# A change to a kernel

A Trainium2 kernel in raw Bass. Each change is traced through the code before it is run; then its result is given, and at the end why.

## The inputs

From the reference program:

~~~python
kernel_name = 'mk_gnn_resnorm_d1_gnn_r8_5285e3'
~~~

The reference program's inputs, by name, type and shape:

~~~text
x: float32 [6250, 128]
src: int32 [200000]
dst: int32 [200000]
L0_gnn_W1: float32 [128, 128]
L0_gnn_b1: float32 [128]
L0_gnn_g1: float32 [128]
L0_gnn_bt1: float32 [128]
L0_gnn_We1: float32 [256, 128]
L0_gnn_be1: float32 [128]
L0_gnn_We2: float32 [128, 1]
L0_gnn_be2: float32 [1]
L0_gnn_Wn1: float32 [128, 128]
L0_gnn_bn1: float32 [128]
L0_gnn_Wn2: float32 [128, 1]
L0_gnn_bn2: float32 [1]
L0_gnn_Wg: float32 [256, 128]
L0_gnn_bg: float32 [128]
L0_gnn_g2: float32 [128]
L0_gnn_bt2: float32 [128]
~~~

## The kernel

This version passes the check below. Parts that the changes do not touch are left out, as marked.

~~~python
import concourse.bass as bass
from concourse import mybir
from contextlib import ExitStack
def gnn_layer(nc, x, src, dst, W1, b1, g1, bt1, We1, be1, We2, be2, Wg, bg, g2, bt2, out):
    f32, bf16, i32, u32 = mybir.dt.float32, mybir.dt.bfloat16, mybir.dt.int32, mybir.dt.uint32
    ALU, ACT, AX = mybir.AluOpType, mybir.ActivationFunctionType, mybir.AxisListType.X
    ds = bass.ds
    P = 128
    EPS = 1e-5
    N, D = x.shape
    E = src.shape[0]
    BLOCKS = -(-N // P)
    LAST = N - (BLOCKS - 1) * P
    STEP = 7
    STEPS = BLOCKS // STEP
    assert D == P and STEPS * STEP == BLOCKS and 96 < LAST < P
    BIG = P * BLOCKS - 1
    W = STEP * D
# ... lines 19 to 25 stand in the diff
    RW = 2048
    RT, RG = RW // P, RW // GE
    ROWS = GROUPS * GE // RW
    FULL = E // RW
    REST = E - FULL * RW
    assert ROWS * RW == GROUPS * GE and 96 < ROWS <= P and FULL == ROWS - 1 and REST
    STAGED = HALF * TILES
# ... lines 33 to 38 stand in the diff
    with ctx:
        def sb(name, shape, dt=f32):
            return ctx.enter_context(nc.sbuf_tensor(name, shape, dt))
        def sem(name):
            return ctx.enter_context(nc.semaphore(name))
        table = nc.dram_tensor("node_table", [BLOCKS * P, 2 * D], f32)
        b_table = nc.dram_tensor("b_table", [NODES, 3 * D], bf16)
        first_dram = nc.dram_tensor("first_dram", [1, GROUPS], f32)
        x_all = sb("x_all", [P, BLOCKS, D])
        h_all = sb("h_all", [P, BLOCKS, D])
        hT_all = sb("hT_all", [P, BLOCKS * P])
        aggrT = sb("aggrT", [P, NODES])
        a_all = aggrT[:, 0:BLOCKS * D].rearrange("p (b f) -> p b f", f=D)
        src_idx = sb("src_idx", [P, EDGE_TILES + SLOTS * TILES], i32)
        dst_in = sb("dst_in", [P, EDGE_TILES])
        region = sb("region", [P, SLOTS * TILES * 2 * D])
        src_rows = region[0:ROWS, 0:RW].bitcast(i32)
        dst_rows = region[0:ROWS, RW:2 * RW].bitcast(i32)
# ... lines 57 to 62 stand in the diff
        onehotT = sb("onehotT", [P, 2, TILES, P], bf16)
        weighted = sb("weighted", [P, 2, TILES, P])
        score = sb("score", [P, 2, TILES])
# ... lines 66 to 79 stand in the diff
        shifts = sb("shifts", [P, BLOCKS + 1])
        eps = sb("eps", [P, 1])
# ... lines 82 to 89 stand in the diff
        first_int = sb("first_int", [P, RG], i32)
        span_int = sb("span_int", [P, RG], i32)
        first_row = sb("first_row", [1, LAG + GROUPS + B_AHEAD], i32)
        more_row = sb("more_row", [1, GROUPS], i32)
        most_more = sb("most_more", [1, 1], i32)
# ... lines 95 to 105 stand in the diff
        iota = psum[:, 6 * BANK:6 * BANK + P]
        x_in = [sem(f"x_in{i}") for i in range(STEPS)]
        x_ready = sem("x_ready")
        src_loaded = sem("src_loaded")
        dst_loaded = sem("dst_loaded")
        params_in = sem("params_in")
        pads_set = sem("pads_set")
# ... lines 113 to 115 left out
        src_cast = sem("src_cast")
        dst_cast = sem("dst_cast")
        cols_T = sem("cols_T")
        cols_out = sem("cols_out")
        extremes_set = sem("extremes_set")
        first_set = sem("first_set")
        span_set = sem("span_set")
# ... lines 123 to 126 left out
        local_set = sem("local_set")
        xT_psum = sem("xT_psum")
        xT_set = sem("xT_set")
        pre_psum = sem("pre_psum")
        pre_set = sem("pre_set")
        stats_set = sem("stats_set")
# ... lines 133 to 158 stand in the diff
        gathered = [sem(f"gathered{i}") for i in range(SLOTS)]
        b_loaded = [sem(f"b_loaded{i}") for i in range(WINDOWS)]
        groups_ready = sem("groups_ready")
# ... lines 162 to 170 left out
        weighted_set = sem("weighted_set")
        sum_psum = sem("sum_psum")
        aggr_set = sem("aggr_set")
# ... lines 174 to 195 stand in the diff
            return t.rearrange("p (b f) -> p b f", f=D)
        def ring_a(slot):
            return ring[:, slot * TILES:(slot + 1) * TILES, 0:D]
        def counts(eng, r):
            held = {k: eng.snap(r * SLOTS + (k + LEAD), min_val=1, max_val=GROUPS + LEAD) for k in range(-4, SLOTS)}
# ... lines 201 to 230 left out
        def add_sums(eng, i, first):
            return eng.tensor_tensor(aggrT[:, ds(first, P)], aggrT[:, ds(first, P)], ps_sum[i], ALU.add)
        block = ctx.enter_context(nc.Block())
        @block.sync
        def _(sp):
            x_blocks = x[0:(BLOCKS - 1) * P, :].rearrange("(b p) f -> p b f", p=P)
            for i in range(STEPS):
# ... lines 238 to 244 stand in the diff
                sp.sem_inc(x_ready, 1)
            sp.wait_ge(first_set, 2)
            sp.dma_start(first_row[0:1, LAG:LAG + GROUPS], first_int[0:ROWS, :]).then_inc(rows_in, 16)
            sp.dma_start(first_dram[0:1, :].rearrange("o (p g) -> (o p) g", g=RG), least[0:ROWS, :]).then_inc(bc_moved, 16)
            sp.wait_ge(span_set, 1)
            sp.dma_start(more_row[0:1, :], span_int[0:ROWS, :]).then_inc(rows_in, 16)
# ... lines 251 to 265 stand in the diff
            for i in range(STEPS):
                sp.wait_ge(lo_set, i + 1)
                sp.dma_start(b_tab[:, i * STEP:(i + 1) * STEP], b_parts[:, i % 2]).then_inc(b_stored[i % 2], 16)
            def load_window(group, window):
                first = sp.value_load(first_row[0:1, ds(group + LAG, 1)], min_val=0, max_val=BIG)
                sp.dma_start(b_window[:, window, :, :], b_table[ds(first, P), :].rearrange("p (k f) -> p k f", k=3)).then_inc(b_loaded[window], 16)
# ... lines 272 to 278 left out
            with sp.Fori(0, ROUNDS) as r:
                at = counts(sp, r)
                for k in range(SLOTS):
                    sp.wait_ge(gathered[k], (r + 1) * (16 * TILES))
                    sp.sem_inc(groups_ready, 1)
                    if k % HALF == HALF - 1:
# ... lines 285 to 291 stand in the diff
            for half in range(2):
                sp.wait_ge(idx_staged[half], 16 * (ROUNDS + 1))
            for j in range(WINDOWS):
                sp.wait_ge(b_loaded[j], 16 * (GROUPS // WINDOWS + (j < B_AHEAD)))
            sp.wait_ge(more_set, 1)
            any_more = sp.value_load(most_more[0:1, 0:1], min_val=0, max_val=BLOCKS)
            with sp.If(any_more > 0):
                sp.wait_ge(edges_done, 1)
                done = sp.alloc_register("sp_done")
                sp.reg_mov(done, 1)
                sp.sem_inc(more["aggr"], 1)
                with sp.Fori(0, GROUPS) as g:
                    n = sp.snap(done, min_val=1, max_val=GROUPS * BLOCKS)
                    sp.wait_ge(more["aggr"], n)
                    sp.dma_start(idx_stage[:, 0, 0:TILES], src_idx[:, ds(g * TILES, TILES)]).then_inc(more["staged"], 16)
                    first = sp.value_load(first_row[0:1, ds(g + LAG, 1)], min_val=0, max_val=BIG)
# ... lines 308 to 315 left out
            with sp.Fori(0, STEPS - 1) as i:
                sp.wait_ge(out_set, i + 1)
                sp.dma_start(steps(out_blocks, i), steps(h_all, i)).then_inc(stored, 16)
            sp.wait_ge(out_set, STEPS)
            sp.dma_start(out_blocks[:, (STEPS - 1) * STEP:BLOCKS - 1, :], h_all[:, (STEPS - 1) * STEP:BLOCKS - 1, :]).then_inc(stored, 16)
            sp.dma_start(out[(BLOCKS - 1) * P:N, :], h_all[0:LAST, BLOCKS - 1, :]).then_inc(stored, 16)
            sp.wait_ge(stored, 16 * (STEPS + 1))
        @block.gpsimd
        def _(pool):
            pool.memset(src_idx[:, EDGE_TILES:], 0).then_inc(consts_set, 1)
            pool.memset(ident[:, :], 0.0).then_inc(consts_zeroed, 1)
            pool.memset(eps[:, :], EPS).then_inc(consts_set, 1)
            pool.iota(iota_sb[:, :], pattern=[[1, P]], base=0, channel_multiplier=0,
                      allow_small_or_imprecise_dtypes=True).then_inc(consts_set, 1)
            pool.iota(shifts[:, :], pattern=[[P, BLOCKS + 1]], base=0, channel_multiplier=0,
                      allow_small_or_imprecise_dtypes=True).then_inc(consts_set, 1)
            pool.wait_ge(consts_zeroed, 1)
            pool.affine_select(out=ident[:, :], in_=ident[:, :], compare_op=ALU.not_equal, fill=1.0,
                               base=0, pattern=[[-1, P]], channel_multiplier=1).then_inc(consts_set, 1)
# ... lines 335 to 344 stand in the diff
                    if k % HALF == 0:
                        pool.wait_ge(idx_staged[half], (r + 1) * 16)
                    pool.wait_ge(slots_free, r * SLOTS + (k + 1))
                    pool.sem_inc(pool_turn, 1)
                    for t in range(TILES):
                        pool.indirect_dma_start(
                            out=ring[:, k * TILES + t, :], out_offset=None, in_=table[:, :],
# ... lines 352 to 355 left out
            with pool.If(any_more > 0):
                with pool.Fori(0, GROUPS) as g:
                    pool.wait_ge(more["staged"], (g + 1) * 16)
                    pool.sem_inc(pool_turn, 1)
                    for t in range(TILES):
                        pool.indirect_dma_start(
# ... lines 362 to 367 stand in the diff
            act.dma_start(b1_bc[:, :], b1.rearrange("(o f) -> o f", o=1).to_broadcast([P, D])).then_inc(first_params_in, 16)
            act.wait_ge(pads_set, 2)
# ... lines 370 to 377 stand in the diff
            act.dma_start(wg_sb[:, :, :], Wg.rearrange("(c k) f -> k c f", c=2)).then_inc(params_in, 16)
# ... lines 379 to 421 stand in the diff
            act.sem_inc(weighted_set, LEAD - 2)
            def weigh_group(at, k):
                act.wait_ge(score_set, at(k))
                sigmoid_score(act, k % 2).then_inc(weight_set, 1)
                act.wait_ge(weight_set, at(k))
                act.wait_ge(sum_psum, at(k - 2))
                weigh(act, k % 2, k % 4).then_inc(weighted_set, 1)
            with act.Fori(0, ROUNDS) as r:
                at = counts(act, r)
                for k in range(SLOTS):
                    act.wait_ge(onehotT_psum, at(k))
                    act.wait_ge(z_psum, at(k - 2))
                    act.activation(onehotT[:, k % 2], ps_onehotT[k % 2], ACT.Copy).then_inc(onehotT_set, 1)
# ... lines 435 to 438 left out
            with act.If(any_more > 0):
                done = act.alloc_register("act_done")
                act.reg_mov(done, 1)
                with act.Fori(0, GROUPS) as g:
                    last = act.value_load(last_window[0:1, ds(g, 1)], min_val=2, max_val=BLOCKS)
                    with act.Fori(1, last) as w:
                        n = act.snap(done, min_val=1, max_val=GROUPS * BLOCKS)
                        act.wait_ge(more["onehotT_psum"], n)
                        act.activation(onehotT[:, 0], ps_onehotT[0], ACT.Copy).then_inc(more["onehotT"], 1)
                        act.wait_ge(more["score"], n)
                        sigmoid_score(act, 0).then_inc(more["weight"], 1)
                        act.wait_ge(more["weight"], n)
# ... lines 451 to 519 stand in the diff
            pe.wait_ge(edge_ready, 1)
            def sum_group(at, k):
                pe.wait_ge(weighted_set, at(k))
                pe.wait_ge(aggr_set, at(k - 2))
                sum_rows(pe, k % 2, k % SLOTS).then_inc(sum_psum, 1)
            with pe.Fori(0, ROUNDS) as r:
                at = counts(pe, r)
                loaded = [pe.snap((r * 2 + j + 1) * 16, min_val=16, max_val=32 * ROUNDS) for j in range(2)]
                for k in range(SLOTS):
                    pe.wait_ge(onehot_set, at(k))
                    pe.wait_ge(onehotT_set, at(k - 2))
                    transpose_onehot(pe, k % 4, k % 2).then_inc(onehotT_psum, 1)
                    sum_group(at, k - 2)
                    pe.wait_ge(score_set, at(k - 2))
                    pe.wait_ge(b_loaded[k % WINDOWS], loaded[k // WINDOWS])
                    pe.wait_ge(onehotT_set, at(k))
# ... lines 536 to 540 left out
            with pe.If(any_more > 0):
                done = pe.alloc_register("pe_done")
                pe.reg_mov(done, 1)
                with pe.Fori(0, GROUPS) as g:
                    last = pe.value_load(last_window[0:1, ds(g, 1)], min_val=2, max_val=BLOCKS)
                    with pe.Fori(1, last) as w:
                        n = pe.snap(done, min_val=1, max_val=GROUPS * BLOCKS)
                        pe.wait_ge(more["onehot"], n)
                        transpose_onehot(pe, 0, 0).then_inc(more["onehotT_psum"], 1)
                        pe.wait_ge(more["onehotT"], n)
                        pe.wait_ge(more["b_loaded"], n * 16)
                        spread_b(pe, 0, 0).then_inc(more["z_psum"], 1)
# ... lines 553 to 653 stand in the diff
                dve.wait_ge(z_psum, at(k))
                add_a(dve, k % 2, k % SLOTS).then_inc(z_added, 1)
                dve.wait_ge(z_added, at(k))
                score_edges(dve, k % 2).then_inc(score_set, 1)
            def add_group(at, k, group):
                first = dve.value_load(first_row[0:1, ds(group + LAG, 1)], min_val=0, max_val=BIG)
                dve.wait_ge(sum_psum, at(k))
                dve.wait_ge(aggr_set, at(k - 1))
                add_sums(dve, k % 2, first).then_inc(aggr_set, 1)
            with dve.Fori(0, ROUNDS) as r:
                at = counts(dve, r)
                for k in range(SLOTS):
                    dve.wait_ge(weighted_set, at(k - 4))
                    spread_onehot(dve, dst_in[:, ds(r * (SLOTS * TILES) + k * TILES, TILES)], onehot[:, k % 4]).then_inc(onehot_set, 1)
# ... lines 668 to 676 left out
            with dve.If(any_more > 0):
                done = dve.alloc_register("dve_done")
                dve.reg_mov(done, 1)
                with dve.Fori(0, GROUPS) as g:
                    first = dve.value_load(first_row[0:1, ds(g + LAG, 1)], min_val=0, max_val=BIG)
                    last = dve.value_load(last_window[0:1, ds(g, 1)], min_val=2, max_val=BLOCKS)
                    with dve.Fori(1, last) as w:
                        n = dve.snap(done, min_val=1, max_val=GROUPS * BLOCKS)
                        dve.tensor_scalar(shifted[:, :], dst_in[:, ds(g * TILES, TILES)], shifts[:, ds(w, 1)], None, ALU.subtract).then_inc(more["shifted"], 1)
# ... lines 686 to 688 left out
                        dve.wait_ge(more["gathered"], (g + 1) * (16 * TILES))
# ... lines 690 to 692 left out
                        dve.wait_ge(more["sum_psum"], n)
                        at_node = dve.snap((first + w * P).with_bounds(min_val=0, max_val=BIG + P))
                        add_sums(dve, 0, at_node).then_inc(more["aggr"], 1)
# ... lines 696 to 733 stand in the diff
    import numpy as _np
    import concourse.bacc as _bacc
# ... lines 736 to 747 left out
~~~

## The check

Each version is built for the chip and then run in the instruction-level simulator with its race detector on. The run must end, and the outputs must be finite and agree with the reference within bounds. A version can fail by a data race, a semaphore race, a deadlock, NaN or inf, wrong values, a read of memory that it has not written, or a refusal by the build. The simulator fills memory that was never written with NaN and refuses most reads of bytes that still belong to an earlier tile. The race detector takes semaphore waits and drains, with what follows from them, as order. Queue order serves between TensorE's matmuls and transposes, except in the row-tile case below; on another engine it does not order a compute instruction's write after an earlier compute instruction's read, whatever the distance. It also counts as data races, when nothing orders them, two engines on one PSUM bank and 32-partition quadrant, reads included; two matmuls from different row tiles of one tiling mode into one bank and quadrant; and two Pool instructions in which different Q7 cores both read or both write the same 16 partitions, the cores being counted from each operand's start partition. A wait on an engine's compute instruction covers its earlier compute instructions. Most reads of SBUF or PSUM bytes last written under another tensor's name are refused, padding included.

## Change 1, to the kernel above

~~~diff
--- before.py
+++ after.py
@@ -19,7 +19,7 @@
     TILES = 4
     SLOTS = 8
     HALF = SLOTS // 2
-    AHEAD = 4
+    AHEAD = 6
     GE = TILES * P
     GROUPS = -(-E // (GE * SLOTS)) * SLOTS
     ROUNDS = GROUPS // SLOTS
@@ -33,6 +33,7 @@
     EDGE_TILES = GROUPS * TILES
     WINDOWS = 4
     B_AHEAD = 3
+    SPLIT = 5
     LAG = 2
     NODES = (BLOCKS + 2) * P
     ctx = ExitStack()
@@ -57,6 +58,7 @@
         src_rows_f = region[0:ROWS, 2 * RW:3 * RW]
         dst_rows_f = region[0:ROWS, 3 * RW:4 * RW]
         ring = region[:, :].rearrange("p (t f) -> p t f", f=2 * D)
+        gates = region[:, 0:BLOCKS * P]
         idx_stage = sb("idx_stage", [P, 2, STAGED], i32)
         b_window = sb("b_window", [P, WINDOWS, 3, D], bf16)
         onehot = sb("onehot", [P, 4, TILES, P], bf16)
@@ -66,14 +68,14 @@
         weight = sb("weight", [P, 2, TILES])
         relu_dot = sb("relu_dot", [P, 2, TILES, D], bf16)
         shifted = sb("shifted", [P, TILES])
-        tmp = sb("tmp", [P, W])
+        xT = sb("xT", [P, 2, W])
         b_f = sb("b_f", [P, 2, W])
         b_parts = sb("b_parts", [P, 2, STEP, 3, D], bf16)
-        gate = sb("gate", [P, W])
         stats = sb("stats", [P, 2, STEP, 6])
         mv = sb("mv", [P, BLOCKS, 2])
         sd = sb("sd", [P, BLOCKS])
         rstd = sb("rstd", [P, BLOCKS])
+        shift = sb("shift", [P, BLOCKS])
         ident = sb("ident", [P, P])
         ident_bf = sb("ident_bf", [P, P], bf16)
         iota_sb = sb("iota_sb", [P, P])
@@ -82,8 +84,8 @@
         w1_sb = sb("w1_sb", [P, D])
         we1_sb = sb("we1_sb", [P, 2 * D])
         wg_sb = sb("wg_sb", [P, 2, D])
-        b1_bc, g1_bc, bt1_bc, be1_bc, we2_bc, bg_bc, g2_bc, bt2_bc = (
-            sb(n, [P, D]) for n in ("b1_bc", "g1_bc", "bt1_bc", "be1_bc", "we2_bc", "bg_bc", "g2_bc", "bt2_bc"))
+        b1_bc, be1_bc, we2_bc, g2_bc, bt2_bc = (sb(n, [P, D]) for n in ("b1_bc", "be1_bc", "we2_bc", "g2_bc", "bt2_bc"))
+        g1_col, bt1_col, bg_col = (sb(n, [P, 1]) for n in ("g1_col", "bt1_col", "bg_col"))
         be2_bc = sb("be2_bc", [P, 1])
         least = sb("least", [P, RG])
         greatest = sb("greatest", [P, RG])
@@ -95,11 +97,11 @@
         last_window = sb("last_window", [1, GROUPS], i32)
         first_bc = sb("first_bc", [P, GROUPS])
         psum = ctx.enter_context(nc.psum_tensor("psum", [P, 4096], f32))
-        ps_x = psum[:, 0:W]
-        ps_h = psum[:, 1024:1024 + W]
-        ps_a = psum[:, 2048:2048 + W]
-        ps_b = psum[:, 3072:3072 + W]
         BANK = 512
+        ps_pair = [psum[:, 2 * i * BANK:2 * i * BANK + W] for i in range(4)]
+        ps_x, ps_pre, ps_a, ps_h = ps_pair
+        ps_b = [ps_pair[3], ps_pair[2]]
+        ps_gate, ps_mix = ps_pair[0:2], ps_pair[2:4]
         ps_onehotT = [psum[:, i * BANK:(i + 1) * BANK].bitcast(bf16)[:, 0:GE].rearrange("p (t n) -> p t n", n=P) for i in range(2)]
         ps_z = [psum[:, (2 + i) * BANK:(3 + i) * BANK].rearrange("p (t f) -> p t f", f=D) for i in range(2)]
         ps_sum = [psum[:, (4 + i) * BANK:(4 + i) * BANK + P] for i in range(2)]
@@ -133,26 +135,27 @@
         mv_set = sem("mv_set")
         sd_set = sem("sd_set")
         rstd_set = sem("rstd_set")
-        centred = sem("centred")
+        shift_set = sem("shift_set")
         normed = sem("normed")
+        normedT_psum = sem("normedT_psum")
+        hT_set = sem("hT_set")
+        h_psum = sem("h_psum")
         h_set = sem("h_set")
-        hT_psum = sem("hT_psum")
-        hT_set = sem("hT_set")
         a_psum = sem("a_psum")
+        a_set = sem("a_set")
         b_psum = sem("b_psum")
-        a_set = sem("a_set")
-        b_set = sem("b_set")
         table_stored = sem("table_stored")
         hi_set = sem("hi_set")
         rest1_set = sem("rest1_set")
         mid_set = sem("mid_set")
         lo_set = sem("lo_set")
+        aggr_begun = sem("aggr_begun")
+        wsum_set = sem("wsum_set")
         edge_ready = sem("edge_ready")
         edges_done = sem("edges_done")
         all_done = sem("all_done")
         b_padded = sem("b_padded")
         b_stored = [sem(f"b_stored{i}") for i in range(2)]
-        aggr_psum = sem("aggr_psum")
         first_params_in = sem("first_params_in")
         xb_set = sem("xb_set")
         idx_staged = [sem(f"idx_staged{i}") for i in range(2)]
@@ -174,22 +177,32 @@
         more = {n: sem("more_" + n) for n in ("staged", "gathered", "b_loaded", "shifted", "onehot", "onehotT_psum", "onehotT",
                                               "z_psum", "z_added", "score", "weight", "weighted", "sum_psum", "aggr")}
         gate_psum = sem("gate_psum")
-        gate_in = sem("gate_in")
         gate_set = sem("gate_set")
-        diff_set = sem("diff_set")
         gated = sem("gated")
+        gated_psum = sem("gated_psum")
         mixed = sem("mixed")
         mv2_set = sem("mv2_set")
         sd2_set = sem("sd2_set")
+        shift2_set = sem("shift2_set")
+        normed2 = sem("normed2")
+        scaled2 = sem("scaled2")
         y_set = sem("y_set")
         mv3_set = sem("mv3_set")
         sd3_set = sem("sd3_set")
+        shift3_set = sem("shift3_set")
         out_set = sem("out_set")
         stored = sem("stored")
         LEAD = 5
         PARAMS = 10
         def steps(t, i):
             return t[:, ds(i * STEP, STEP)]
+        def at_step(t, i):
+            return t[:, i * STEP:(i + 1) * STEP]
+        def columns(t, i):
+            return t[:, i * W:(i + 1) * W]
+        def list_columns(n):
+            q = n % 4
+            return psum[:, BANK * q:BANK * q + 4 * ROWS].rearrange("q (j p) -> q j p", j=4)
         def step_bc(v):
             return v[:, :].unsqueeze(1).to_broadcast([P, STEP, D])
         def grid(t):
@@ -238,7 +251,7 @@
                 n = STEP if i < STEPS - 1 else STEP - 1
                 sp.dma_start(x_all[:, i * STEP:i * STEP + n, :],
                              x_blocks[:, i * STEP:i * STEP + n, :]).then_inc(x_in[i], 16)
-            sp.wait_ge(pads_set, 5)
+            sp.wait_ge(pads_set, 4)
             sp.dma_start(x_all[0:LAST, BLOCKS - 1, :], x[(BLOCKS - 1) * P:N, :]).then_inc(x_in[STEPS - 1], 16)
             for i in range(STEPS):
                 sp.wait_ge(x_in[i], 16 if i < STEPS - 1 else 32)
@@ -251,15 +264,19 @@
             sp.wait_ge(bc_moved, 16)
             sp.dma_start(first_bc[:, :], first_dram[0:1, :].to_broadcast([P, GROUPS])).then_inc(bc_in, 16)
             tab = table[:, :].rearrange("(b p) f -> p b f", p=P)
-            with sp.Fori(0, STEPS) as i:
+            def store_table(i):
                 sp.wait_ge(h_set, i + 1)
                 sp.dma_start(steps(tab, i)[:, :, D:2 * D], steps(h_all, i)).then_inc(table_stored, 16)
                 sp.wait_ge(a_set, i + 1)
                 sp.dma_start(steps(tab, i)[:, :, 0:D], steps(a_all, i)).then_inc(table_stored, 16)
-            sp.wait_ge(cols_out, 8)
+            with sp.Fori(0, STEPS - 1) as i:
+                store_table(i)
+            sp.wait_ge(cols_out, 4)
             for half in range(2):
                 sp.dma_start(idx_stage[:, half, :], src_idx[:, half * STAGED:(half + 1) * STAGED]).then_inc(idx_staged[half], 16)
             sp.sem_inc(slots_free, AHEAD)
+            store_table(STEPS - 1)
+            sp.wait_ge(pads_set, 5)
             for i in range(2):
                 sp.dma_start(b_table[(BLOCKS + i) * P:(BLOCKS + i + 1) * P, :].rearrange("p (k f) -> p k f", k=3), onehot[:, i, 0:3, :]).then_inc(b_padded, 16)
             b_tab = b_table[0:BLOCKS * P, :].rearrange("(b p) (k f) -> p b k f", p=P, k=3)
@@ -285,7 +302,7 @@
                         half = k // HALF
                         sp.dma_start(idx_stage[:, half, :],
                                      src_idx[:, ds((r + 1) * (SLOTS * TILES) + half * STAGED, STAGED)]).then_inc(idx_staged[half], 16)
-                    sp.wait_ge(sum_psum, at(k - AHEAD))
+                    sp.wait_ge(sum_psum, at(k + AHEAD - SLOTS))
                     sp.sem_inc(slots_free, 1)
                     sp.wait_ge(z_psum, at(k - 1))
                     load_window(r * SLOTS + (k + B_AHEAD), (k + B_AHEAD) % WINDOWS)
@@ -335,10 +352,11 @@
             pool.wait_ge(src_loaded, 32)
             pool.tensor_copy(src_rows_f, src_rows).then_inc(src_cast, 1)
             pool.wait_ge(params_in, 16 * PARAMS)
-            pool.wait_ge(xT_psum, STEPS)
             with pool.Fori(0, STEPS) as i:
+                pool.wait_ge(xT_psum, i + 1)
                 pool.tensor_tensor(steps(x_all, i), steps(x_all, i), step_bc(bt2_bc), ALU.add).then_inc(xb_set, 1)
             pool.wait_ge(table_stored, 32 * STEPS)
+            pool.wait_ge(cols_T, 8)
             with pool.Fori(0, ROUNDS) as r:
                 for k in range(SLOTS):
                     half, c = k // HALF, (k % HALF) * TILES
@@ -362,6 +380,9 @@
                             out=ring[:, t, :], out_offset=None, in_=table[:, :],
                             in_offset=bass.IndirectOffsetOnAxis(ap=idx_stage[:, 0, t:t + 1].bitcast(u32), axis=0),
                         ).then_inc(more["gathered"], 16)
+            with pool.Fori(0, STEPS) as i:
+                pool.wait_ge(scaled2, i + 1)
+                pool.tensor_tensor(steps(h_all, i), steps(h_all, i), steps(x_all, i), ALU.add).then_inc(y_set, 1)
         @block.scalar
         def _(act):
             act.dma_start(w1_sb[:, :], W1[:, :]).then_inc(first_params_in, 16)
@@ -370,8 +391,9 @@
             for rows, edges, loaded in ((dst_rows, dst, dst_loaded), (src_rows, src, src_loaded)):
                 act.dma_start(rows[0:FULL, :], edges[0:FULL * RW].rearrange("(p e) -> p e", e=RW)).then_inc(loaded, 16)
                 act.dma_start(rows[FULL:ROWS, 0:REST], edges[FULL * RW:E].rearrange("(p e) -> p e", p=1)).then_inc(loaded, 16)
-            for dst_bc, v in ((g1_bc, g1), (bt1_bc, bt1), (be1_bc, be1), (we2_bc, We2.rearrange("f o -> (f o)")),
-                              (bg_bc, bg), (g2_bc, g2), (bt2_bc, bt2), (be2_bc, be2)):
+            for col, v in ((g1_col, g1), (bt1_col, bt1), (bg_col, bg)):
+                act.dma_start(col[:, :], v.rearrange("(f o) -> f o", o=1)).then_inc(params_in, 16)
+            for dst_bc, v in ((be1_bc, be1), (we2_bc, We2.rearrange("f o -> (f o)")), (g2_bc, g2), (bt2_bc, bt2), (be2_bc, be2)):
                 n = v.shape[0]
                 act.dma_start(dst_bc[:, :], v.rearrange("(o f) -> o f", o=1).to_broadcast([P, n])).then_inc(params_in, 16)
             act.dma_start(we1_sb[:, :].rearrange("k (c f) -> k c f", c=2), We1.rearrange("(c k) f -> k c f", c=2)).then_inc(params_in, 16)
@@ -379,43 +401,50 @@
             act.preload_act_table(ACT.Sqrt)
             act.wait_ge(consts_set, 5)
             act.activation(ident_bf[:, :], ident[:, :], ACT.Copy).then_inc(ident_bf_set, 1)
-            act.wait_ge(dst_loaded, 32)
-            act.activation(dst_rows_f, dst_rows, ACT.Copy).then_inc(dst_cast, 1)
-            for n in range(8):
-                rows, q = n // 4, n % 4
-                act.wait_ge(cols_T, n + 1)
-                ps = psum[:, 512 * n:512 * n + 4 * ROWS].rearrange("q (j p) -> q j p", j=4)
-                col = (dst_in[:, :] if rows == 0 else src_idx[:, 0:EDGE_TILES]).rearrange("q (p j) -> q j p", j=RT)
-                act.activation(col[:, 4 * q:4 * q + 4, :], ps, ACT.Copy).then_inc(cols_out, 1)
-            with act.Fori(0, STEPS) as i:
+            def xT_out(i):
                 act.wait_ge(xT_psum, i + 1)
-                act.activation(tmp[:, :], ps_x, ACT.Copy).then_inc(xT_set, 1)
-            act.wait_ge(mv_set, STEPS)
-            act.activation(sd[:, :], mv[:, :, 1], ACT.Sqrt, bias=eps[:, 0:1]).then_inc(sd_set, 1)
-            def relu_h(i, n):
-                act.wait_ge(normed, n)
-                act.activation(steps(h_all, i), steps(h_all, i), ACT.Relu).then_inc(h_set, 1)
-            def hT_out(i, n):
-                act.wait_ge(hT_psum, n)
-                act.activation(hT_all[:, ds(i * W, W)], ps_x, ACT.Copy).then_inc(hT_set, 1)
-            def a_out(i, n):
-                act.wait_ge(a_psum, n)
-                act.activation(steps(a_all, i), grid(ps_a), ACT.Copy).then_inc(a_set, 1)
-            relu_h(0, 1)
-            hT_out(0, 1)
-            with act.Fori(0, STEPS - 1) as i:
-                relu_h(i + 1, i + 2)
-                a_out(i, i + 1)
-                hT_out(i + 1, i + 2)
-            a_out(STEPS - 1, STEPS)
+                act.activation(xT[:, i % 2, :], ps_x, ACT.Copy).then_inc(xT_set, 1)
+            def deviations(b0, b1):
+                return act.activation(sd[:, b0:b1], mv[:, b0:b1, 1], ACT.Sqrt, bias=eps[:, 0:1])
+            def normalise(i):
+                for b in range(i * STEP, (i + 1) * STEP):
+                    last = act.activation(h_all[:, b, :], h_all[:, b, :], ACT.Identity, bias=shift[:, b:b + 1], scale=rstd[:, b:b + 1])
+                return last
+            xT_out(0)
+            for turn in range(STEPS + 2):
+                i = turn - 2
+                if i >= 0:
+                    act.wait_ge(params_in, 16 * PARAMS)
+                    act.wait_ge(normedT_psum, i + 1)
+                    act.activation(columns(hT_all, i), ps_h, ACT.Relu, bias=bt1_col[:, 0:1], scale=g1_col[:, 0:1]).then_inc(hT_set, 1)
+                if turn + 1 < STEPS:
+                    xT_out(turn + 1)
+                if 1 <= turn <= STEPS:
+                    act.wait_ge(shift_set, turn)
+                    normalise(turn - 1).then_inc(normed, 1)
+                if i >= 0:
+                    act.wait_ge(h_psum, i + 1)
+                    act.activation(at_step(h_all, i), grid(ps_h), ACT.Copy).then_inc(h_set, 1)
+                if turn < STEPS:
+                    act.wait_ge(mv_set, turn + 1)
+                    deviations(turn * STEP, (turn + 1) * STEP).then_inc(sd_set, 1)
+                if turn == 3:
+                    act.wait_ge(dst_loaded, 32)
+                    act.activation(dst_rows_f, dst_rows, ACT.Copy).then_inc(dst_cast, 1)
+            def middle(i):
+                act.wait_ge(rest1_set, i + 1)
+                act.activation(b_parts[:, i % 2, :, 1, :], grid(b_f[:, i % 2, :]), ACT.Copy).then_inc(mid_set, 1)
             for i in range(STEPS):
-                b_step = grid(b_f[:, i % 2, :])
-                act.wait_ge(b_set, i + 1)
+                act.wait_ge(b_psum, i + 1)
                 if i >= 2:
                     act.wait_ge(b_stored[i % 2], 16 * (i // 2))
-                act.activation(b_parts[:, i % 2, :, 0, :], b_step, ACT.Copy).then_inc(hi_set, 1)
-                act.wait_ge(rest1_set, i + 1)
-                act.activation(b_parts[:, i % 2, :, 1, :], b_step, ACT.Copy).then_inc(mid_set, 1)
+                act.activation(b_parts[:, i % 2, :, 0, :], grid(ps_b[i % 2]), ACT.Copy).then_inc(hi_set, 1)
+                if i:
+                    middle(i - 1)
+            middle(STEPS - 1)
+            act.wait_ge(table_stored, 32 * STEPS)
+            with act.Fori(0, STEPS) as i:
+                act.activation(aggrT[:, ds(i * W, W)], hT_all[:, ds(i * W, W)], ACT.Copy, scale=-1.0).then_inc(aggr_begun, 1)
             act.preload_act_table(ACT.Sigmoid)
             act.sem_inc(onehotT_set, LEAD - 1)
             act.sem_inc(weight_set, LEAD - 2)
@@ -451,69 +480,100 @@
                         weigh(act, 0, 0).then_inc(more["weighted"], 1)
                         act.reg_add(done, done, 1)
             for i in range(STEPS):
-                act.wait_ge(gate_in, i + 1)
-                if i:
-                    act.wait_ge(gated, i)
-                act.activation(gate[:, :], ps_a, ACT.Sigmoid).then_inc(gate_set, 1)
-            act.wait_ge(mv2_set, STEPS)
-            act.activation(sd[:, :], mv[:, :, 1], ACT.Sqrt, bias=eps[:, 0:1]).then_inc(sd2_set, 1)
-            act.wait_ge(mv3_set, STEPS)
-            act.activation(sd[:, :], mv[:, :, 1], ACT.Sqrt, bias=eps[:, 0:1]).then_inc(sd3_set, 1)
+                act.wait_ge(gate_psum, i + 1)
+                act.activation(columns(gates, i), ps_gate[i % 2], ACT.Sigmoid, bias=bg_col[:, 0:1]).then_inc(gate_set, 1)
+            act.wait_ge(mv2_set, SPLIT)
+            deviations(0, SPLIT * STEP).then_inc(sd2_set, 1)
+            for turn in range(STEPS + 2):
+                if turn == 1:
+                    act.wait_ge(mv2_set, STEPS)
+                    deviations(SPLIT * STEP, BLOCKS).then_inc(sd2_set, 1)
+                if turn < STEPS:
+                    act.wait_ge(shift2_set, 1 if turn < SPLIT else 2)
+                    normalise(turn).then_inc(normed2, 1)
+                if turn >= 2:
+                    act.wait_ge(shift3_set, turn - 1)
+                    normalise(turn - 2).then_inc(out_set, 1)
+                if 1 <= turn <= STEPS:
+                    act.wait_ge(mv3_set, turn)
+                    deviations((turn - 1) * STEP, turn * STEP).then_inc(sd3_set, 1)
         @block.tensor
         def _(pe):
             pe.wait_ge(consts_set, 5)
             pe.wait_ge(ident_bf_set, 1)
-            for n in range(8):
-                pe.wait_ge(dst_cast if n < 4 else src_cast, 1)
-                rows = dst_rows_f if n < 4 else src_rows_f
+            def transpose_list(n):
+                rows = src_rows_f if n < 4 else dst_rows_f
                 for j in range(4):
                     c = (4 * (n % 4) + j) * P
-                    last = pe.transpose(psum[:, BANK * n + j * ROWS:BANK * n + (j + 1) * ROWS], rows[:, c:c + P], ident[0:ROWS, 0:ROWS])
-                last.then_inc(cols_T, 1)
-            def transpose_x(i, n):
-                pe.wait_ge(x_ready, n)
-                if n != 1:
-                    pe.wait_ge(xT_set, n - 1)
+                    last = pe.transpose(list_columns(n)[:, j, :], rows[:, c:c + P], ident[0:ROWS, 0:ROWS])
+                return last
+            def transpose_x(i):
+                pe.wait_ge(x_ready, i + 1)
+                if i:
+                    pe.wait_ge(xT_set, i)
                 for t in range(STEP):
                     last = pe.transpose(ps_x[:, t * P:(t + 1) * P], x_all[:, i * STEP + t, :], ident[:, :])
                 last.then_inc(xT_psum, 1)
-            def product_x(i, n):
-                pe.wait_ge(xT_set, n)
-                if n != 1:
-                    pe.wait_ge(pre_set, n - 1)
+            def product_x(i):
+                pe.wait_ge(xT_set, i + 1)
+                if i:
+                    pe.wait_ge(pre_set, i)
                 for t in range(STEP):
-                    last = pe.matmul(ps_h[:, t * P:(t + 1) * P], tmp[:, t * P:(t + 1) * P], w1_sb[:, :], start=True, stop=True)
+                    last = pe.matmul(ps_pre[:, t * P:(t + 1) * P], xT[:, i % 2, t * P:(t + 1) * P], w1_sb[:, :], start=True, stop=True)
                 last.then_inc(pre_psum, 1)
-            pe.wait_ge(cols_out, 8)
+            def transpose_normed(i):
+                pe.wait_ge(normed, i + 1)
+                if i:
+                    pe.wait_ge(h_set, i)
+                for t in range(STEP):
+                    last = pe.transpose(ps_h[:, t * P:(t + 1) * P], h_all[:, i * STEP + t, :], ident[:, :])
+                last.then_inc(normedT_psum, 1)
+            def transpose_h(i):
+                pe.wait_ge(hT_set, i + 1)
+                for t in range(STEP):
+                    b = i * STEP + t
+                    last = pe.transpose(ps_h[:, t * P:(t + 1) * P], hT_all[:, b * P:(b + 1) * P], ident[:, :])
+                last.then_inc(h_psum, 1)
+            def product_h(i, ps, half):
+                for t in range(STEP):
+                    b = i * STEP + t
+                    last = pe.matmul(ps[:, t * D:(t + 1) * D], hT_all[:, b * P:(b + 1) * P], we1_sb[:, half * D:(half + 1) * D], start=True, stop=True)
+                return last
+            transpose_x(0)
             pe.wait_ge(first_params_in, 32)
+            for turn in range(STEPS + 2):
+                i = turn - 2
+                if i >= 0:
+                    transpose_normed(i)
+                if turn + 1 < STEPS:
+                    transpose_x(turn + 1)
+                if turn < STEPS:
+                    product_x(turn)
+                if turn == STEPS:
+                    pe.wait_ge(src_cast, 1)
+                    pe.wait_ge(pre_set, STEPS)
+                    for n in range(4):
+                        transpose_list(n).then_inc(cols_T, 1)
+                if turn == STEPS + 1:
+                    pe.wait_ge(dst_cast, 1)
+                    for n in range(4, 8):
+                        pe.wait_ge(cols_out, n - 3)
+                        transpose_list(n).then_inc(cols_T, 1)
+                if i >= 0:
+                    transpose_h(i)
+                    if i:
+                        pe.wait_ge(a_set, i)
+                    else:
+                        pe.wait_ge(params_in, 16 * PARAMS)
+                    product_h(i, ps_a, 0).then_inc(a_psum, 1)
             for i in range(STEPS):
-                transpose_x(i, i + 1)
-                product_x(i, i + 1)
-            def transpose_h(i, n):
-                pe.wait_ge(h_set, n)
-                if n != 1:
-                    pe.wait_ge(hT_set, n - 1)
-                for t in range(STEP):
-                    last = pe.transpose(ps_x[:, t * P:(t + 1) * P], h_all[:, i * STEP + t, :], ident[:, :])
-                last.then_inc(hT_psum, 1)
-            def product_h(i, ps, half):
-                for t in range(i * STEP, (i + 1) * STEP):
-                    c = t - i * STEP
-                    last = pe.matmul(ps[:, c * D:(c + 1) * D], hT_all[:, t * P:(t + 1) * P], we1_sb[:, half * D:(half + 1) * D], start=True, stop=True)
-                return last
-            pe.wait_ge(params_in, 16 * PARAMS)
-            transpose_h(0, 1)
-            for i in range(STEPS):
-                if i + 1 < STEPS:
-                    transpose_h(i + 1, i + 2)
-                pe.wait_ge(hT_set, i + 1)
-                if i:
-                    pe.wait_ge(a_set, i)
-                product_h(i, ps_a, 0).then_inc(a_psum, 1)
-            for i in range(STEPS):
-                if i:
-                    pe.wait_ge(b_set, i)
-                product_h(i, ps_b, 1).then_inc(b_psum, 1)
+                if i == 0:
+                    pe.wait_ge(h_set, STEPS)
+                elif i == 1:
+                    pe.wait_ge(a_set, STEPS)
+                else:
+                    pe.wait_ge(rest1_set, i - 1)
+                product_h(i, ps_b[i % 2], 1).then_inc(b_psum, 1)
             pe.sem_inc(onehotT_psum, LEAD - 1)
             pe.sem_inc(z_psum, LEAD - 1)
             pe.sem_inc(sum_psum, LEAD - 3)
@@ -553,101 +613,111 @@
                         pe.wait_ge(more["weighted"], n)
                         sum_rows(pe, 0, 0).then_inc(more["sum_psum"], 1)
                         pe.reg_add(done, done, 1)
-            pe.wait_ge(all_done, 1)
-            for i in range(STEPS):
-                if i:
-                    pe.wait_ge(diff_set, i)
+            def transpose_gated(i):
+                pe.wait_ge(gated, i + 1)
+                if i >= 2:
+                    pe.wait_ge(mixed, i - 1)
                 for t in range(STEP):
                     b = i * STEP + t
-                    last = pe.transpose(ps_x[:, t * P:(t + 1) * P], aggrT[:, b * P:(b + 1) * P], ident[:, :])
-                last.then_inc(aggr_psum, 1)
+                    last = pe.transpose(ps_mix[i % 2][:, t * P:(t + 1) * P], gates[:, b * P:(b + 1) * P], ident[:, :])
+                last.then_inc(gated_psum, 1)
+            pe.wait_ge(all_done, 1)
+            pe.wait_ge(wsum_set, 1)
+            for i in range(STEPS):
+                if i >= 2:
+                    pe.wait_ge(gate_set, i - 1)
+                for c, n in ((0, BANK), (BANK, W - BANK)):
+                    cols = slice(i * W + c, i * W + c + n)
+                    pe.matmul(ps_gate[i % 2][:, c:c + n], wg_sb[:, 0, :], hT_all[:, cols], start=True, stop=False)
+                    last = pe.matmul(ps_gate[i % 2][:, c:c + n], wg_sb[:, 1, :], aggrT[:, cols], start=False, stop=True)
+                last.then_inc(gate_psum, 1)
                 if i:
-                    pe.wait_ge(gate_set, i)
-                for t in range(STEP):
-                    b = i * STEP + t
-                    pe.matmul(ps_a[:, t * D:(t + 1) * D], hT_all[:, b * P:(b + 1) * P], wg_sb[:, 0, :], start=True, stop=False)
-                    last = pe.matmul(ps_a[:, t * D:(t + 1) * D], aggrT[:, b * P:(b + 1) * P], wg_sb[:, 1, :], start=False, stop=True)
-                last.then_inc(gate_psum, 1)
+                    transpose_gated(i - 1)
+            transpose_gated(STEPS - 1)
         @block.vector
         def _(dve):
+            dve.memset(dst_rows[96:ROWS, :], BIG).then_inc(pads_set, 1)
             dve.memset(src_rows[96:ROWS, :], 0).then_inc(pads_set, 1)
-            dve.memset(dst_rows[96:ROWS, :], BIG).then_inc(pads_set, 1)
             dve.memset(x_all[96:P, BLOCKS - 1, :], 0.0).then_inc(pads_set, 1)
+            dve.memset(first_row[:, :], 0).then_inc(pads_set, 1)
             dve.memset(onehot[:, :, :, :], 0.0).then_inc(pads_set, 1)
             dve.memset(weighted[:, :, :, :], 0.0)
-            dve.memset(first_row[:, :], 0).then_inc(pads_set, 1)
-            dve.wait_ge(dst_loaded, 32)
-            by_group = dst_rows.rearrange("p (g e) -> p g e", e=GE)
-            dve.tensor_reduce(least[0:ROWS, :], by_group, AX, ALU.min).then_inc(first_set, 1)
-            dve.tensor_reduce(greatest[0:ROWS, :], by_group, AX, ALU.max).then_inc(extremes_set, 1)
-            dve.wait_ge(extremes_set, 1)
-            dve.tensor_copy(first_int[0:ROWS, :], least[0:ROWS, :]).then_inc(first_set, 1)
-            dve.tensor_tensor(span_int[0:ROWS, :], greatest[0:ROWS, :], least[0:ROWS, :], ALU.subtract).then_inc(span_set, 1)
-            def statistics(t, i, done, n):
+            def statistics(i, done, n):
                 for c in range(STEP):
-                    last = dve.bn_stats(stats[:, n % 2, c, :], t[:, i * STEP + c, :])
+                    last = dve.bn_stats(stats[:, n % 2, c, :], h_all[:, i * STEP + c, :])
                 last.then_inc(stats_set, 1)
                 dve.wait_ge(stats_set, n + 1)
                 for c in range(STEP):
                     last = dve.bn_aggr(mv[:, i * STEP + c, :], stats[:, n % 2, c, :])
                 last.then_inc(done, 1)
-            def normalise(t, i, scale_bc, shift, n, done):
-                blocks = range(i * STEP, (i + 1) * STEP)
-                for b in blocks:
-                    last = dve.scalar_tensor_tensor(t[:, b, :], t[:, b, :], mv[:, b, 0:1], scale_bc[:, :], ALU.subtract, ALU.mult)
-                last.then_inc(centred, 1)
-                dve.wait_ge(centred, n)
-                for b in blocks:
-                    last = dve.scalar_tensor_tensor(t[:, b, :], t[:, b, :], rstd[:, b:b + 1], shift(b), ALU.mult, ALU.add)
-                last.then_inc(done, 1)
-            def at_step(t, i):
-                return t[:, i * STEP:(i + 1) * STEP]
+            def reciprocals(b0, b1, done, n):
+                dve.reciprocal(rstd[:, b0:b1], sd[:, b0:b1]).then_inc(rstd_set, 1)
+                dve.wait_ge(rstd_set, n + 1)
+                dve.scalar_tensor_tensor(shift[:, b0:b1], mv[:, b0:b1, 0], -1.0, rstd[:, b0:b1], ALU.mult, ALU.mult).then_inc(done, 1)
+            def copy_list(n):
+                q = n % 4
+                dve.wait_ge(cols_T, n + 1)
+                cols = (src_idx[:, 0:EDGE_TILES] if n < 4 else dst_in[:, :]).rearrange("q (p j) -> q j p", j=RT)[:, 4 * q:4 * q + 4, :]
+                if n < 4:
+                    return dve.tensor_copy(cols, list_columns(n))
+                first = first_bc[:, :].rearrange("q (p g) -> q g p", g=RG)[:, q:q + 1, :]
+                return dve.tensor_tensor(cols, list_columns(n), first.to_broadcast([P, 4, ROWS]), ALU.subtract)
             dve.wait_ge(first_params_in, 32)
-            for i in range(STEPS):
-                dve.wait_ge(pre_psum, i + 1)
-                dve.tensor_tensor(at_step(h_all, i), grid(ps_h), step_bc(b1_bc), ALU.add).then_inc(pre_set, 1)
-                dve.wait_ge(pre_set, i + 1)
-                statistics(h_all, i, mv_set, i)
-            dve.wait_ge(params_in, 16 * PARAMS)
-            dve.wait_ge(sd_set, 1)
-            dve.reciprocal(rstd[:, :], sd[:, :]).then_inc(rstd_set, 1)
-            dve.wait_ge(rstd_set, 1)
-            for i in range(STEPS):
-                normalise(h_all, i, g1_bc, lambda b: bt1_bc[:, :], i + 1, normed)
-            dve.wait_ge(cols_out, 8)
+            for turn in range(STEPS + 2):
+                i = turn - 2
+                if turn < STEPS:
+                    dve.wait_ge(pre_psum, turn + 1)
+                    dve.tensor_tensor(at_step(h_all, turn), grid(ps_pre), step_bc(b1_bc), ALU.add).then_inc(pre_set, 1)
+                    dve.wait_ge(pre_set, turn + 1)
+                    statistics(turn, mv_set, turn)
+                if turn == 2:
+                    dve.wait_ge(dst_loaded, 32)
+                    by_group = dst_rows.rearrange("p (g e) -> p g e", e=GE)
+                    dve.tensor_reduce(least[0:ROWS, :], by_group, AX, ALU.min).then_inc(first_set, 1)
+                    dve.tensor_reduce(greatest[0:ROWS, :], by_group, AX, ALU.max).then_inc(extremes_set, 1)
+                    dve.wait_ge(extremes_set, 1)
+                    dve.tensor_copy(first_int[0:ROWS, :], least[0:ROWS, :]).then_inc(first_set, 1)
+                    dve.tensor_tensor(span_int[0:ROWS, :], greatest[0:ROWS, :], least[0:ROWS, :], ALU.subtract).then_inc(span_set, 1)
+                    dve.wait_ge(params_in, 16 * PARAMS)
+                if turn == STEPS:
+                    for n in range(4):
+                        copy_list(n).then_inc(cols_out, 1)
+                if i >= 0:
+                    dve.wait_ge(a_psum, i + 1)
+                    dve.tensor_tensor(at_step(a_all, i), grid(ps_a), step_bc(be1_bc), ALU.add).then_inc(a_set, 1)
+                if turn < STEPS:
+                    dve.wait_ge(sd_set, turn + 1)
+                    reciprocals(turn * STEP, (turn + 1) * STEP, shift_set, turn)
             dve.wait_ge(bc_in, 16)
-            by_tile = dst_in[:, :].rearrange("p (g t) -> p g t", t=TILES)
-            dve.tensor_tensor(by_tile, by_tile, first_bc[:, :].unsqueeze(2).to_broadcast([P, GROUPS, TILES]), ALU.subtract).then_inc(local_set, 1)
+            for n in range(4, 8):
+                copy_list(n).then_inc(cols_out, 1)
             dve.wait_ge(rows_in, 32)
             dve.tensor_scalar(more_row[:, :], more_row[:, :], 7, None, ALU.arith_shift_right).then_inc(local_set, 1)
-            dve.wait_ge(local_set, 2)
+            dve.wait_ge(local_set, 1)
             dve.tensor_reduce(most_more[:, :], more_row[:, :], AX, ALU.max)
             dve.tensor_scalar(last_window[:, :], more_row[:, :], 1.0, 1.0, ALU.max, ALU.add).then_inc(more_set, 1)
-            def b_out(i):
-                dve.wait_ge(b_psum, i + 1)
-                dve.tensor_tensor(grid(b_f[:, i % 2, :]), grid(ps_b), step_bc(be1_bc), ALU.add).then_inc(b_set, 1)
-            b_out(0)
+            dve.tensor_tensor(wg_sb[:, 0, :], wg_sb[:, 0, :], wg_sb[:, 1, :], ALU.add).then_inc(wsum_set, 1)
+            dve.memset(ring[:, (SLOTS - LAG) * TILES:, :], 0.0)
+            def low(i):
+                dve.wait_ge(mid_set, i + 1)
+                dve.tensor_tensor(b_parts[:, i % 2, :, 2, :], grid(b_f[:, i % 2, :]), b_parts[:, i % 2, :, 1, :], ALU.subtract).then_inc(lo_set, 1)
             for i in range(STEPS):
-                b_step = grid(b_f[:, i % 2, :])
-                if i + 1 < STEPS:
-                    if i:
-                        dve.wait_ge(lo_set, i)
-                    b_out(i + 1)
                 dve.wait_ge(hi_set, i + 1)
-                dve.tensor_tensor(b_step, b_step, b_parts[:, i % 2, :, 0, :], ALU.subtract).then_inc(rest1_set, 1)
-                dve.wait_ge(mid_set, i + 1)
-                dve.tensor_tensor(b_parts[:, i % 2, :, 2, :], b_step, b_parts[:, i % 2, :, 1, :], ALU.subtract).then_inc(lo_set, 1)
-            dve.wait_ge(table_stored, 32 * STEPS)
-            dve.memset(aggrT[:, :], 0.0)
-            dve.memset(ring[:, (SLOTS - LAG) * TILES:, :], 0.0)
+                if i >= 2:
+                    dve.wait_ge(lo_set, i - 1)
+                dve.tensor_tensor(grid(b_f[:, i % 2, :]), grid(ps_b[i % 2]), b_parts[:, i % 2, :, 0, :], ALU.subtract).then_inc(rest1_set, 1)
+                if i:
+                    low(i - 1)
+            low(STEPS - 1)
+            dve.memset(aggrT[:, BLOCKS * P:], 0.0)
             dve.memset(ps_z[1], 0.0)
             dve.wait_ge(consts_set, 5)
-            dve.wait_ge(b_set, STEPS)
             dve.tensor_copy(iota, iota_sb[:, :]).then_inc(edge_ready, 1)
             dve.wait_ge(edge_ready, 1)
             dve.sem_inc(onehot_set, LEAD - 1)
             dve.sem_inc(z_added, LEAD - 2)
             dve.sem_inc(score_set, LEAD - 2)
+            dve.wait_ge(aggr_begun, STEPS)
             dve.sem_inc(aggr_set, LEAD - 3)
             def score_group(at, k):
                 dve.wait_ge(groups_ready, at(k))
@@ -696,38 +766,33 @@
                         dve.wait_ge(more["aggr"], n + 1)
                         dve.reg_add(done, done, 1)
             dve.sem_inc(all_done, 1)
+            def mix(i):
+                dve.wait_ge(gated_psum, i + 1)
+                dve.tensor_tensor(at_step(h_all, i), at_step(h_all, i), grid(ps_mix[i % 2]), ALU.add).then_inc(mixed, 1)
+                dve.wait_ge(mixed, i + 1)
+                statistics(i, mv2_set, STEPS + i)
             for i in range(STEPS):
-                dve.wait_ge(aggr_psum, i + 1)
+                dve.wait_ge(gate_set, i + 1)
+                dve.tensor_tensor(columns(gates, i), columns(gates, i), columns(aggrT, i), ALU.mult).then_inc(gated, 1)
                 if i:
-                    dve.wait_ge(mixed, i)
-                dve.tensor_tensor(grid(tmp[:, :]), grid(ps_x), at_step(h_all, i), ALU.subtract).then_inc(diff_set, 1)
-                dve.wait_ge(gate_psum, i + 1)
-                dve.tensor_tensor(grid(ps_a), grid(ps_a), step_bc(bg_bc), ALU.add).then_inc(gate_in, 1)
-                if i:
-                    statistics(h_all, i - 1, mv2_set, STEPS + i - 1)
-                dve.wait_ge(diff_set, i + 1)
-                dve.wait_ge(gate_set, i + 1)
-                dve.tensor_tensor(tmp[:, :], tmp[:, :], gate[:, :], ALU.mult).then_inc(gated, 1)
-                dve.wait_ge(gated, i + 1)
-                dve.tensor_tensor(at_step(h_all, i), grid(tmp[:, :]), at_step(h_all, i), ALU.add).then_inc(mixed, 1)
-            dve.wait_ge(mixed, STEPS)
-            statistics(h_all, STEPS - 1, mv2_set, 2 * STEPS - 1)
+                    mix(i - 1)
             dve.wait_ge(sd2_set, 1)
-            dve.reciprocal(rstd[:, :], sd[:, :]).then_inc(rstd_set, 1)
-            dve.wait_ge(rstd_set, 2)
-            dve.wait_ge(xb_set, STEPS)
-            for i in range(STEPS):
-                normalise(h_all, i, g2_bc, lambda b: x_all[:, b, :], STEPS + i + 1, y_set)
-            for i in range(STEPS):
-                dve.wait_ge(y_set, i + 1)
-                statistics(h_all, i, mv3_set, 2 * STEPS + i)
-            dve.wait_ge(sd3_set, 1)
-            dve.reciprocal(rstd[:, :], sd[:, :]).then_inc(rstd_set, 1)
-            dve.wait_ge(rstd_set, 3)
-            for i in range(STEPS):
-                for b in range(i * STEP, (i + 1) * STEP):
-                    last = dve.tensor_scalar(h_all[:, b, :], h_all[:, b, :], mv[:, b, 0:1], rstd[:, b:b + 1], ALU.subtract, ALU.mult)
-                last.then_inc(out_set, 1)
+            reciprocals(0, SPLIT * STEP, shift2_set, STEPS)
+            mix(STEPS - 1)
+            dve.wait_ge(sd2_set, 2)
+            reciprocals(SPLIT * STEP, BLOCKS, shift2_set, STEPS + 1)
+            dve.wait_ge(params_in, 16 * PARAMS)
+            for turn in range(STEPS + 2):
+                if turn < STEPS:
+                    dve.wait_ge(normed2, turn + 1)
+                    dve.tensor_tensor(at_step(h_all, turn), at_step(h_all, turn), step_bc(g2_bc), ALU.mult).then_inc(scaled2, 1)
+                if turn >= 2:
+                    i = turn - 2
+                    dve.wait_ge(sd3_set, i + 1)
+                    reciprocals(i * STEP, (i + 1) * STEP, shift3_set, STEPS + 2 + i)
+                if 1 <= turn <= STEPS:
+                    dve.wait_ge(y_set, turn)
+                    statistics(turn - 1, mv3_set, 2 * STEPS + turn - 1)
 _INS = ["x", "src", "dst", "L0_gnn_W1", "L0_gnn_b1", "L0_gnn_g1", "L0_gnn_bt1", "L0_gnn_We1", "L0_gnn_be1", "L0_gnn_We2",
         "L0_gnn_be2", "L0_gnn_Wg", "L0_gnn_bg", "L0_gnn_g2", "L0_gnn_bt2"]
 def kernel(**inputs):
~~~

### Trace

1. Hunks in diff order.
- AHEAD 4→6, SPLIT=5, `gates` over `region`.
- `tmp` and `gate` give way to `xT` (two halves); `shift` and three `[P,1]` columns are added.
- PSUM becomes four two-bank pairs: ps_x 0-1, ps_pre 2-3, ps_a 4-5, ps_h 6-7. ps_b, ps_gate, ps_mix and `list_columns` (banks 0-3) reuse them.
- Semaphores renamed and added.
- sync: pads_set 4, table stores split, cols_out 4, `at(k + AHEAD - SLOTS)`.
- gpsimd: per-step x+bt2, wait on cols_T 8, final residual add.
- scalar, tensor, vector: the preamble is pipelined by turn; aggrT starts at -hT; the gate is computed in transposed layout; the tail is pipelined.

2. Ring with AHEAD=6. At sp trip k, `sum_psum >= at(k-2)` = 8r+k+3, then slots_free reaches 8r+k+7, which admits group 8r+k+6, in slot (k-2)%8. sum_psum starts at 2 and PE trip k sums group k-2, giving 8r+k+3: exactly that slot's last reader. At r=0, k=0 the dummy sum reads slot 6, zeroed by `ring[:, (SLOTS - LAG) * TILES:, :]`; the initial six gathers use slots 0-5. PE trip k needs windows up to k, loaded at sp trip k-3, and groups_ready only up to sp trip k-2. No cycle. Index k-2 ≥ -2 lies inside `held`.

3. Is `region` reused too early? In floats: src_rows 0-2047, dst_rows 2048-4095, src_rows_f 4096-6143, dst_rows_f 6144-8191. Slots 6-7 are dst_rows_f; the memset follows copy_list(7), which waits cols_T 8. Gathers into slots 0-5 wait cols_T 8 (both casts and all list transposes done) and table_stored, which follows a_set and so DVE's reduces of dst_rows. Closed.

4. Preamble cycle check. PE turn t: normed transpose t-2, x transpose t+1, product t, h transpose t-2, a product t-2. ACT turn t: hT t-2, xT t+1, normalise t-1 (shift_set t), h t-2, deviations t. DVE turn t: pre t, a t-2, reciprocals t.
Turn 2: PE needs normed 1, from ACT turn 1, from shift_set 1, DVE turn 0. ACT waits h_psum 1, which needs hT_set 1, already issued at the turn's start. DVE waits a_psum 1, for which PE has only params_in to wait. Turn t: PE's a_set t-2 comes from DVE turn t-1. Turn STEPS: PE lists 0-3 need pre_set STEPS, which DVE issued a turn earlier; DVE copies them. Turn STEPS+1: lists 4-7 wait cols_out 1-4, all from turn STEPS. No cycle.

5. Buffers there. xT half (t+1)%2 is rewritten after xT_psum t+2, whose transpose follows product t-1 on PE; the Trainium skill states that matmuls complete in program order. ps_x waits xT_set; ps_pre waits pre_set; ps_h is overwritten by transpose_h after hT_set and by the next normed transpose after h_set. Banks 0-3 are free for lists: the last product waited xT_set STEPS, and pre_set STEPS is explicit. PE and DVE never share a list bank, through cols_out n-3.

6. List arithmetic. Column p*16+4q+j belongs to group p*4+q; `"q (p g) -> q g p"` at q gives exactly that group's first node. One PSUM input and one SBUF input are legal on VectorE. bc_in precedes n=4. src_idx is complete at cols_out 4, before idx_staged DMAs; its padding was memset before consts_set 5, which PE awaited. pads_set 4 covers x_all and first_row; 5 covers onehot before its DMA.

7. Parameters. Three column loads, five broadcasts, We1 and Wg make 10 = PARAMS. The column DMA has single-element rows, slow but the Trainium skill gives only a cost for that. Relu with `[P,1]` scale and bias from PSUM is legal, and in hT layout the partition is the feature, so g1_col and bt1_col fit.

8. b split. b's i=0 uses banks 6-7 after h_set STEPS; i=1 uses 4-5 after a_set STEPS; i≥2 waits rest1_set i-1. ACT reads, then DVE after hi_set. b_f half reuse waits lo_set i-1, which follows mid_set. ACT i=2 needs b_stored[0] 16, from low(0), which DVE runs at i=1 after mid_set 1, issued by ACT at i=1. be1 moved from b to a; the sum a+b is unchanged. iota in bank 6 follows low(6), hence mid_set 7 and rest1_set 7. memset of ps_z[1] (bank 3) follows DVE's own read in copy_list(7); the wait on local_set 1 covers it.

9. aggrT. a_all aliases it; ACT's `scale=-1.0` copy waits table_stored in full, after DMA reads. DVE releases aggr_set only after aggr_begun STEPS, and memsets the disjoint tail. Algebra: (Wt+Wb)h + Wb(aggr-h) equals Wt h + Wb aggr; h + gate*(aggr-h) is the old mix. wsum_set guards wg_sb, and DVE awaited params_in at turn 2.

10. Gate phase. Gate matmuls cover 512 and 384 columns, one bank each, with start then stop. Pair i%2 waits gate_set i-1; ps_mix waits mixed i-1. PE i=3 needs gated 3 and mixed 1; DVE gives mixed 1 at i=1. After gate(6), DVE finishes mix(5), ACT has mv2_set 5 and gives sd2_set 1; PE's last transpose waits mixed 5. DVE then runs mix(6), and ACT turn 1 gets mv2_set 7. `gates` overwrites ring bytes only after all_done via gate_psum.

11. Tail. DVE turn t: normed2 t+1, sd3_set t-1, y_set t. ACT turn t-1 supplies sd3_set t-1 from mv3_set t-1, DVE turn t-1. Last: ACT turn 8 needs shift3_set 7, DVE turn 8, from sd3_set 7, ACT turn 7, from mv3_set 7, DVE turn 7. rstd_set numbers run 0..6, 7, 8, 9..15 without gaps. Stats numbers run 0..20; the wait on stats_set n covers the older bn_aggr. SD, mv, shift and rstd rewrites each follow their reader through mv3, sd3 or normed2.

12. Does Pool's residual add read x_all safely? xb_set is no longer awaited. The write and read are both Pool, on the same partitions, so each Q7 core handles its own share. Between them lie pool_turn increments and gathers issued after the adds, whose consumers lead to scaled2. Some gather and pool_turn lines are left out, so how the detector joins them is not seen; this remains a small residual risk. PE's reads of x_all are ordered by `pool.wait_ge(xT_psum, i + 1)`.

13. Weighing. Every new wait has an earlier producer, and bank and region reuse are each closed by a named semaphore. The riskiest access is the dropped xb_set wait, closed in effect by same-core order and the chain to `pool.wait_ge(scaled2, i + 1)`. Space barely changes: xT equals tmp plus gate. The forecast is a pass.

Verdict before the run: it passes the check (chance of passing: 77 in 100).

### Result

The version failed with a data race.

~~~text
RaceCondition: Single-core race (core 0)
READ(x_all) without proper synchronization with prior op WRITE(x_all) which is Pool instruction #13, but this READ is only synchronized with Pool instructions through #12.
Prior Instruction I-551 :  PL TensorTensor out=[dt.float32@x_all_set:R[Pool_tmp_558][[6272, 128], [1, 896]]] in=[dt.float32@x_all_set:R[Pool_tmp_558][[6272, 128], [1, 896]], dt.float32@bt2_bc_set:[[128, 128], [0, 7], [1, 128]]] op=AluOpType.add  update:S[xb_set]++1
Current Instruction I-754 :  PL TensorTensor out=[dt.float32@h_all_set:R[Pool_tmp_761][[6272, 128], [1, 896]]] in=[dt.float32@h_all_set:R[Pool_tmp_761][[6272, 128], [1, 896]], dt.float32@x_all_set:R[Pool_tmp_763][[6272, 128], [1, 896]]] op=AluOpType.add  update:S[y_set]++1
~~~

## Trying a fix

Step 12 named this fault but discounted it. The READ of x_all in I-754, the residual add, is ordered only through Pool instruction #12, while the WRITE by I-551 is #13. The repair is a wait on xb_set, which I-551 increments, before the last Pool loop.

~~~diff
--- before.py
+++ after.py
@@ -381,4 +381,5 @@
                             in_offset=bass.IndirectOffsetOnAxis(ap=idx_stage[:, 0, t:t + 1].bitcast(u32), axis=0),
                         ).then_inc(more["gathered"], 16)
+            pool.wait_ge(xb_set, STEPS)
             with pool.Fori(0, STEPS) as i:
                 pool.wait_ge(scaled2, i + 1)
~~~

Each of the STEPS adds of x and bt2 raises xb_set once, so the wait for STEPS covers every write of x_all before the residual loop reads it. The producers stand earlier in the same Pool program and depend on nothing after the wait, so no deadlock arises. No space or count changes. What remains is a second race or a wrong value in the rewritten tail that the first report hid; the printed waits there appear closed. Chance of passing: 85 in 100.

The patched version passed the check.

The pass confirms that a wait on `xb_set` closes the reported race and that nothing else in change 1 fails this check; the patched version was not run on a chip. The patch cures the missing order and keeps the whole change. The first residual add now waits for all STEPS adds, which stand earlier in the same Pool program. A wait for `i + 1` inside the loop is another place, which no run tested.

## Why change 1 failed

The deciding rule is the check's: the race detector takes semaphore waits and drains, with what follows from them, as order, and between compute instructions it grants queue order only to TensorE's matmuls and transposes, except across row tiles. On Pool a compute instruction issued earlier is therefore not one that has completed. Before the change the reader was DVE's `normalise`, and the deleted `dve.wait_ge(xb_set, STEPS)` protected it.

Whether a chip is harmed is unclear. Both operands start at partition 0, so each Q7 core rereads its own partitions, while the stale read that the Trainium skill's GPSIMD Engine Reference describes is one of partitions that a different core wrote. The long edge phase also separates the two.

The trace in hindsight. Step 12 looked at the exact pair and noted "xb_set is no longer awaited", then argued it away with "each Q7 core handles its own share" and with gathers whose consumers "lead to scaled2", leaving "a small residual risk". Same-core order was assumed to count for the detector, and the completion of a later gather was assumed to cover the adds issued before it; the run shows that neither closed the pair. The code gave the warning before the run: after the change `xb_set` has an increment and no printed wait, while the add and its reader sit on one engine. Step 13 repeated the error with "closed in effect by same-core order", and named this as the riskiest access yet forecast a pass. The patched version needed only the wait that step 12 had missed. Step 12's PE part holds: `pool.wait_ge(xT_psum, i + 1)` orders the transposes' reads before the add.

To carry over. When a change moves a consumer onto the engine that produced the data, check that an explicit drain, or a wait which covers the producer's completion, survives; between TensorE's matmuls and transposes queue order serves, except across row tiles. A semaphore left with increments and no wait is a sign to look for such a wait or drain.
